# A change to a kernel

A Trainium2 kernel in raw Bass. Each change is traced through the code before it is run; then its result is given, and at the end why.

## The inputs

From the reference program:

~~~python
kernel_name = 'mk_gnn_resnorm_d2_gnn_r8_86a6dd'
~~~

The reference program's inputs, by name, type and shape:

~~~text
x: float32 [6250, 48]
src: int32 [200000]
dst: int32 [200000]
edge_attr_40: float32 [200000, 40]
edge_weight: float32 [200000]
node_type_119: int32 [6250]
node_vec: float32 [6250]
L1_gnn_W1: float32 [48, 40]
L1_gnn_b1: float32 [48]
L1_gnn_W2: float32 [48, 48]
L1_gnn_b2: float32 [48]
L1_gnn_emb: float32 [119, 32]
L1_gnn_adaptW: float32 [32, 32]
L1_gnn_gamma: float32 [48]
L1_gnn_beta: float32 [48]
~~~

## The kernel

This version passes the check below. Parts that the changes do not touch are left out, as marked.

~~~python
from contextlib import ExitStack, contextmanager
from math import pi
import concourse.bass as bass
from concourse import mybir
F32 = mybir.dt.float32
BF16 = mybir.dt.bfloat16
F16 = mybir.dt.float16
I32 = mybir.dt.int32
U32 = mybir.dt.uint32
ALU = mybir.AluOpType
ACT = mybir.ActivationFunctionType
AX = mybir.AxisListType.X
# ... lines 13 to 24 left out
def gnn(nc, x, src, dst, edge_attr, edge_weight, node_type, node_vec, W1, b1, W2, b2, emb, adaptW, gamma, beta, out):
# ... lines 26 to 37 left out
    with ExitStack() as ctx:
# ... lines 39 to 67 left out
        NWIN = 49
        PROP = 24
        W0 = NWIN - PROP
# ... lines 71 to 81 left out
        WT = 32
# ... lines 83 to 93 left out
        assert 2 * W0 == ND and FILLED < W0
# ... lines 95 to 272 left out
        def index_edges(pair_k, pair_b, zero, win, io_k, dst_sb, src_sb, ew, et, zt, s_edges, s_zt, s_zd, s_degT):
            with ExitStack() as c:
# ... lines 275 to 328 left out
                with nc.Block() as block:
# ... lines 330 to 371 left out
                    def _(pool):
# ... lines 373 to 383 left out
                        win.pool_start(pool)
# ... lines 385 to 515 left out
                            nc.vector.tensor_tensor(combo[:, :, :], dl[:, :, :], f_i[:, :, :], ALU.add).then_inc(s_pair, 1)
                            if 1 <= g < NG - 1:
                                types(g + 1)
                        nc.vector.drain().then_inc(s_deg, 1)
                        nc.vector.tensor_reduce(bad[:, 2:3], degp[:, :, :].rearrange("p c d -> p (c d)"), AX, ALU.add)
                        nc.vector.drain().then_inc(s_bad, 1)
                        dve.wait_ge(s_badT, 1)
                        nc.vector.tensor_reduce(flags[:, 2:3], bad_row[:, 0:2], AX, ALU.add)
                        nc.vector.tensor_scalar(flags[:, 0:1], bad_row[:, 2:3], float(E), None, ALU.not_equal)
        def edge_windows(c):
            CT = 8
            chunks = [(a, min(a + CT, WT)) for a in range(0, WT, CT)]
            pairs_of = lambda q: (chunks[q][1] - chunks[q][0]) // 2
            assert WT % CT == 0 and len(chunks) % 2 == 0
            MC = len(chunks)
            NW = 19
            kwin = sb("w_kwin", [P, WT], I32, c)
            cwin = sb("w_cwin", [P, WT], F32, c)
            attr = sb("w_attr", [P, WT, R], F32, c)
            attrT = sb("w_attrT", [2 * R, CT // 2, P], F32, c)
            hid = sb("w_hid", [2 * H + 1, CT // 2, P], F32, c)
            f_i = sb("w_fi", [P, 5, WT], I32, c)
            d_f = sb("w_df", [P, WT], F32, c)
            base_e = sb("w_basee", [P, WT], F32, c)
            same = sb("w_same", [P, WT], BF16, c)
            diag = sb("w_diag", [P, P], BF16, c)
            before = sb("w_before", [P, P], BF16, c)
            label = sb("w_label", [P, 1], F32, c)
            held = sb("w_held", [P, 1], F32, c)
            whole = sb("w_whole", [P, 1], F32, c)
            carry = sb("w_carry", [P, NB], F32, c)
            firsts = sb("w_firsts", [P, NB], F32, c)
            off_b = sb("w_offb", [P, NB], BF16, c)
            ahead = sb("w_ahead", [P, 1], F32, c)
            meta = sb("w_meta", [P, WT, 3], F32, c)
            inv = sb("w_inv", [P, WT], F32, c)
            sx = sb("w_sx", [P, WT], F32, c)
            sxb = sb("w_sxb", [P, WT], BF16, c)
            dcol = sb("w_dcol", [P, 1], F32, c)
            home = sb("w_home", [P, WT], F32, c)
            rcol = sb("w_rcol", [P, 1], F32, c)
            io_s = sb("w_ios", [P, NB, WT], BF16, c)
            cont = sb("w_cont", [P, NB, WT], BF16, c)
            go_on = sb("w_goon", [P, WT], BF16, c)
            oh = sb("w_oh", [P, NB, WT], BF16, c)
            run = sb("w_run", [P, NB, WT], BF16, c)
            tot = sb("w_tot", [P, NB], BF16, c)
            to_here = sb("w_tohere", [P, P], BF16, c)
            rk = sb("w_rk", [P, NB, WT], BF16, c)
            rank = sb("w_rank", [P, WT], F32, c)
            rmax = sb("w_rmax", [P, 1], F32, c)
            pos = sb("w_pos", [P, WT], F32, c)
            slot = sb("w_slot", [P, WT], U32, c)
            pay = sb("w_pay", [P, WT, PW], F32, c)
            pT = ps("w_pT", [P, 512], c=c)
            pH = ps("w_pH", [P, 512], c=c)
            pG = ps("w_pG", [P, 2, 512], c=c)
            pR = ps("w_pR", [P, 512], c=c)
            seed = dram("seed", [CT * P, 4])
            s_init, s_kf, s_win, s_attr = sem("w_init"), sem("w_kf"), sem("w_win"), sem("w_attr")
            s_T, s_aT, s_h, s_hid, s_g = sem("w_T"), sem("w_aT"), sem("w_h"), sem("w_hid"), sem("w_g")
            s_pay, s_free = sem("w_pay"), sem("w_free")
            s_sc = [sem(f"w_sc{q}") for q in range(MC)]
            s_diag, s_lab, s_tot, s_off, s_offb, s_ch = sem("w_diag"), sem("w_lab"), sem("w_tot"), sem("w_off"), sem("w_offb"), sem("w_ch")
            s_pe, s_pool, s_sp = sem("w_pe"), sem("w_pool"), sem("w_sp")
            last_n = chunks[-1][1] - chunks[-1][0]
            def load_keys(sp, w):
                at = sp.value_load(block_at[0:1, bass.ds(w, 1)], min_val=0, max_val=E - WE)
                sp.wait_ge(s_kf, w + 1)
                sp.sem_inc(s_sp, 1)
                sp.dma_start(kwin[:, :], keyT[bass.ds(at, WE)].rearrange("(p j) -> p j", p=P)).then_inc(s_win, 16)
                sp.dma_start(cwin[:, :], cwT[bass.ds(at, WE)].rearrange("(p j) -> p j", p=P)).then_inc(s_win, 16)
                return at
            def load_attr(sp, w, at):
                sp.wait_ge(s_T, w * MC + MC)
                sp.sem_inc(s_sp, 1)
                sp.dma_start(attr[:, :, :], edge_attr[bass.ds(at, WE), :].rearrange("(p j) f -> p j f", p=P)).then_inc(s_attr, 16)
            def pool_start(pool):
                pool.wait_ge(s_init, 1)
                for n in range(last_n):
# ... lines 596 to 602 stand in the diff
                    for t in range(a, b):
                        if before_each:
# ... lines 605 to 614 stand in the diff
                pe.sem_inc(s_T, MC)
                pe.sem_inc(s_h, 1)
                pe.sem_inc(s_g, 1)
            def transposes(pe, w, q):
                if q == 0:
                    pe.wait_ge(s_attr, w * 16 + 16)
                    pe.sem_inc(s_pe, 1)
                pe.wait_ge(s_aT, w * MC + q + 1)
                pe.sem_inc(s_pe, 1)
                for i in range(pairs_of(q)):
                    t = chunks[q][0] + 2 * i
                    x_ = nc.tensor.transpose(pT[0:2 * R, i * P:(i + 1) * P], attr[:, t:t + 2, :].rearrange("p t f -> p (t f)"), ident[:, :])
                x_.then_inc(s_T, 1)
            def hidden(pe, w, q):
                n = pairs_of(q)
                pe.wait_ge(s_aT, w * MC + q + 2)
                pe.wait_ge(s_hid, w * MC + q + 1)
                pe.sem_inc(s_pe, 1)
                nc.tensor.matmul(pH[0:2 * H, 0:n * P], w1T2[:, :],
                                 attrT[:, 0:n, :].rearrange("r t e -> r (t e)")).then_inc(s_h, 1)
            def gates(pe, w, q):
                pe.wait_ge(s_hid, w * MC + q + 2)
                pe.wait_ge(s_pay, w * MC + q + 1)
                pe.sem_inc(s_pe, 1)
                for i in range(pairs_of(q)):
                    x_ = nc.tensor.matmul(pG[:, q % 2, i * 2 * H:(i + 1) * 2 * H], hid[:, i, :], w2T2[:, :])
                x_.then_inc(s_g, 1)
            def pe_parts(pe, w, n):
                if 2 <= n < MC + 2:
                    gates(pe, w, n - 2)
                if 1 <= n < MC + 1:
                    hidden(pe, w, n - 1)
                if n < MC:
                    transposes(pe, w, n)
            def labels(pe, w):
                pe.wait_ge(s_diag, w + 1)
                nc.tensor.matmul(pR[:, P:2 * P], ones_w[:, :], diag[:, :]).then_inc(s_lab, 1)
            def offsets(pe, w):
                pe.wait_ge(s_tot, w + 1)
                nc.tensor.matmul(pR[:, 0:NB], before[:, :], tot[:, :]).then_inc(s_off, 1)
            def act_offsets(act, w):
                act.wait_ge(s_off, w + 1)
                nc.scalar.activation(off_b[:, :], pR[:, 0:NB], ACT.Copy).then_inc(s_offb, 1)
            def act_start(act):
                act.wait_ge(s_init, 1)
                nc.scalar.activation(hid[:, :, :].rearrange("h t e -> h (t e)"),
                                     ones[0:2 * H + 1, 0:1].to_broadcast([2 * H + 1, CT // 2 * P]), ACT.Copy).then_inc(s_hid, 1)
                act.wait_ge(s_hid, 1)
                act.sem_inc(s_aT, 1)
            def act_parts(act, w, n):
                if 1 <= n < MC + 1:
                    q = n - 1
                    m = pairs_of(q)
                    act.wait_ge(s_h, w * MC + q + 2)
                    act.wait_ge(s_g, w * MC + q + 1)
                    nc.scalar.activation(hid[0:2 * H, 0:m, :].rearrange("h t e -> h (t e)"), pH[0:2 * H, 0:m * P],
                                         ACT.Silu, bias=b1c2[:, :]).then_inc(s_hid, 1)
                if n < MC:
                    m = pairs_of(n)
                    act.wait_ge(s_T, w * MC + n + 1 + MC)
                    act.wait_ge(s_h, w * MC + n + 1)
                    nc.scalar.activation(attrT[:, 0:m, :].rearrange("r t e -> r (t e)"), pT[0:2 * R, 0:m * P],
                                         ACT.Copy).then_inc(s_aT, 1)
            def dve_start(dve):
                nc.vector.memset(pay[:, :, :], 0.0)
                nc.vector.memset(slot[:, :], 0)
                nc.vector.memset(go_on[:, :], 0.0)
                nc.vector.memset(dcol[:, :], 0.0)
                nc.vector.memset(rtop[:, :], 0.0)
                nc.vector.memset(dtop[:, :], 0.0)
                nc.vector.memset(held[:, :], -1.0)
                nc.vector.memset(carry[:, :], 0.0)
                nc.vector.tensor_scalar(to_here[:, :], above_b[:, :], last_p[:, :], None, ALU.add)
                nc.vector.drain().then_inc(s_init, 1)
                dve.sem_inc(s_kf, 1)
                dve.sem_inc(s_pay, 2)
            def window_chain(dve, w, done):
                chain = Chain(dve, s_ch, w * NW)
                chain.n = done
                return chain
            def fields(dve, w):
                step = window_chain(dve, w, 0)
                dve.wait_ge(s_win, w * 32 + 32)
                nc.vector.tensor_copy(meta[:, :, 0:1], cwin[:, :].unsqueeze(2))
                nc.vector.tensor_scalar(f_i[:, 1, :], kwin[:, :], 20, None, ALU.logical_shift_right)
                nc.vector.tensor_scalar(f_i[:, 0, :], kwin[:, :], 7, 63, ALU.logical_shift_right, ALU.bitwise_and)
                nc.vector.tensor_scalar(f_i[:, 2, :], kwin[:, :], P - 1, None, ALU.bitwise_and)
                step(nc.vector.tensor_scalar(f_i[:, 3, :], kwin[:, :], 13, P - 1, ALU.logical_shift_right, ALU.bitwise_and))
                dve.sem_inc(s_kf, 1)
                nc.vector.tensor_copy(rcol[:, :], repeated[:, bass.ds(w, 1)])
                nc.vector.tensor_scalar(f_i[:, 4, :], f_i[:, 1, :], float(-(-65536 // DG)), None, ALU.mult)
                step(nc.vector.tensor_copy(d_f[:, :], f_i[:, 1, :]))
                step(nc.vector.tensor_scalar(diag[:, :], ident_b[:, :], d_f[:, 0:1], None, ALU.mult))
                dve.sem_inc(s_diag, 1)
                nc.vector.tensor_tensor(label[:, :], held[:, :], d_f[:, WT - 1:WT], ALU.subtract)
                nc.vector.tensor_scalar(sx[:, :], f_i[:, 0, :], rcol[:, :], None, ALU.add)
                nc.vector.tensor_scalar(f_i[:, 4, :], f_i[:, 4, :], 16, None, ALU.logical_shift_right)
                nc.vector.tensor_tensor(go_on[:, 1:WT], d_f[:, 1:WT], d_f[:, 0:WT - 1], ALU.is_equal)
                nc.vector.tensor_scalar(same[:, :], d_f[:, :], d_f[:, 0:1], None, ALU.is_equal)
                step(nc.vector.tensor_tensor(ahead[:, :], d_f[:, WT - 1:WT], dcol[:, :], ALU.subtract))
                nc.vector.scalar_tensor_tensor(label[:, :], label[:, :], last_p[:, :], d_f[:, WT - 1:WT], ALU.mult, ALU.add)
                nc.vector.tensor_scalar(meta[:, :, 1:3], f_i[:, 2:4, :].rearrange("p c t -> p t c"), 1.0, None, ALU.add)
                nc.vector.tensor_copy(sxb[:, :], sx[:, :])
                nc.vector.scalar_tensor_tensor(base_e[:, :], f_i[:, 4, :], float(NB * DG * P - DG), d_f[:, :], ALU.mult, ALU.add)
                nc.vector.tensor_scalar(home[:, :], sx[:, :], HOME, -float(DG), ALU.mult, ALU.add)
                nc.vector.tensor_scalar(dcol[:, :], dcol[:, :], 1.0, None, ALU.add)
                nc.vector.tensor_tensor(dtop[:, :], dtop[:, :], ahead[:, :], ALU.max)
                step(nc.vector.tensor_copy(cont[:, :, :], go_on[:, :].unsqueeze(1).to_broadcast([P, NB, WT])))
                nc.vector.tensor_copy(held[:, :], d_f[:, WT - 1:WT])
                nc.vector.tensor_tensor(whole[:, :], d_f[:, 0:1], d_f[:, WT - 1:WT], ALU.is_equal)
                nc.vector.tensor_tensor(home[:, :], home[:, :], base_e[:, :], ALU.add)
                step(nc.vector.tensor_tensor(oh[:, :, :], io_s[:, :, :], sxb[:, :].unsqueeze(1).to_broadcast([P, NB, WT]), ALU.is_equal))
                assert step.n == 6
            def counts(dve, w):
                step = window_chain(dve, w, 6)
                flat = lambda a: a[:, :, :].rearrange("p s j -> p (s j)")
                step(nc.vector.tensor_tensor_scan(flat(run), flat(cont), flat(oh), 0.0, ALU.mult, ALU.add))
                dve.wait_ge(s_lab, w + 1)
                nc.vector.scalar_tensor_tensor(before[:, :], pR[:, P:2 * P], label[:, :], to_here[:, :], ALU.is_equal, ALU.mult)
                step(nc.vector.tensor_tensor(firsts[:, :], carry[:, :], run[:, :, WT - 1], ALU.subtract))
                step(nc.vector.scalar_tensor_tensor(tot[:, :], firsts[:, :], last_p[:, :], run[:, :, WT - 1], ALU.mult, ALU.add))
                dve.sem_inc(s_tot, 1)
                assert step.n == 9
            def ranks(dve, w, part):
                step = window_chain(dve, w, {1: 9, 2: 10, 3: 13}[part])
                if part == 1:
                    dve.wait_ge(s_offb, w + 1)
                    nc.vector.scalar_tensor_tensor(carry[:, :], off_b[:, :], whole[:, :], run[:, :, WT - 1], ALU.mult, ALU.add)
                    step(nc.vector.tensor_tensor(rk[:, :, :], off_b[:, :].unsqueeze(2).to_broadcast([P, NB, WT]),
                                                 same[:, :].unsqueeze(1).to_broadcast([P, NB, WT]), ALU.mult))
                if part == 2:
                    step(nc.vector.tensor_tensor(rk[:, :, :], rk[:, :, :], run[:, :, :], ALU.add))
                    step(nc.vector.tensor_tensor(rk[:, :, :], rk[:, :, :], oh[:, :, :], ALU.mult))
                    step(nc.vector.tensor_reduce(rank[:, :], rk[:, :, :].rearrange("p s j -> p j s"), AX, ALU.add))
                if part == 3:
                    nc.vector.tensor_reduce(rmax[:, :], rank[:, :], AX, ALU.max)
                    step(nc.vector.scalar_tensor_tensor(pos[:, :], rank[:, :], float(DG), home[:, :], ALU.mult, ALU.add))
                    step(nc.vector.tensor_tensor(rtop[:, :], rtop[:, :], rmax[:, :], ALU.max))
                    assert step.n == 15
            def rows_out(dve, w, q):
                a, b = chunks[q]
                step = window_chain(dve, w, 15 + q)
                dve.wait_ge(s_g, w * MC + q + 2)
                dve.wait_ge(s_free, w * MC + q + 1)
                nc.vector.tensor_copy(pay[:, a:b, H:PW], meta[:, a:b, :])
                nc.vector.tensor_copy(slot[:, a:b], pos[:, a:b])
                step(nc.vector.tensor_tensor(pay[:, a:b, 0:H], pG[:, q % 2, 0:(b - a) * H].rearrange("p (t f) -> p t f", f=H),
                                             meta[:, a:b, 0].unsqueeze(2).to_broadcast([P, b - a, H]), ALU.mult))
                dve.sem_inc(s_pay, 1)
            win = Windows()
            win.turns, win.chunks = MC + 2, MC
            win.io_s, win.rtop, win.dtop, win.pT = io_s, rtop, dtop, pT
# ... lines 767 to 773 stand in the diff
            return win
        def adjacency(win, pair_k, pair_b, zero, io_k, s_zd, s_degT):
            NBAT = 8
            PT = GB // NBAT
            OB = 8
            with ExitStack() as c:
                ohb = sb("ohb", [P, OB, PT, P], BF16, c)
                ohk = sb("ohk", [P, OB, PT, KG], BF16, c)
                adj = sb("adj", [P, 2, NB, P], BF16, c)
                pA = ps("pA", [P, 2, 512], c=c)
                s_clear, s_turn, s_poolgo = sem("a_clear"), sem("a_turn"), sem("a_poolgo")
                s_node = sem("a_node")
                s_oh, s_grp, s_ev = sem("a_oh"), sem("a_grp"), sem("a_ev")
                s_st = [sem("a_st0"), sem("a_st1")]
                with nc.Block() as block:
                    MARKS = 2 * NBAT
                    @block.sync
                    def _(sp):
                        at_zd = 16 * DG
                        with sp.Fori(0, FILLED) as w:
                            at_w = win.load_keys(sp, w)
                            win.load_attr(sp, w, at_w)
                            sp.wait_ge(s_zd, w * 32 + at_zd)
                            sp.sem_inc(s_clear, 1)
                            for n in range(2):
                                sp.dma_start(stretch(2 * w + DG + n), zero[:, :].unsqueeze(1)).then_inc(s_zd, 16)
                        sp.wait_ge(s_zd, 16 * (DG + 2 * FILLED))
                        sp.wait_ge(s_degT, 16)
                        node_in(sp, x_sb, x, s_node)
                        sp.dma_start(gb[:, 0, :], gamma.rearrange("(o n) -> o n", o=1).to_broadcast([P, H])).then_inc(s_node, 16)
                        sp.dma_start(gb[:, 1, :], beta.rearrange("(o n) -> o n", o=1).to_broadcast([P, H])).then_inc(s_node, 16)
                        with nc.allow_non_contiguous_dma(reason="a word per node"):
                            node_in(sp, mult.rearrange("p (b o) -> p b o", o=1), node_vec.rearrange("(n o) -> n o", o=1), s_node)
                            node_in(sp, z_sb.rearrange("p (b o) -> p b o", o=1), node_type.rearrange("(n o) -> n o", o=1), s_node)
                            sp.dma_start(deg[:, :], degT.rearrange("(b p) -> p b", p=P)).then_inc(s_degT, 16)
                        with sp.Fori(FILLED, W0) as w:
                            at_w = win.load_keys(sp, w)
                            win.load_attr(sp, w, at_w)
                            sp.sem_inc(s_clear, 1)
                        sp.wait_ge(s_degT, 32)
# ... lines 814 to 825 stand in the diff
                        def one_hots(D, b):
                            at = bass.ds(D * GB + b * PT, PT)
                            dve.wait_ge(s_grp, D * (2 * NBAT) + 2 * b + 2)
                            nc.vector.tensor_tensor(ohb[:, b % OB, :, :].rearrange("p q (a t) -> p q a t", t=2), twos(P),
                                                    pair_b[:, at, :].unsqueeze(2).to_broadcast([P, PT, P // 2, 2]), ALU.is_equal)
                            last = nc.vector.tensor_tensor(ohk[:, b % OB, :, :].rearrange("p q (a t) -> p q a t", t=2), twos(KG),
                                                           pair_k[:, at, :].unsqueeze(2).to_broadcast([P, PT, KG // 2, 2]), ALU.is_equal)
                            last.then_inc(s_oh, 1)
                        with dve.Fori(0, W0) as w:
                            for turn in range(MARKS):
                                one_hots(2 * w + turn // NBAT, turn % NBAT)
                                if turn == 0:
                                    win.fields(dve, w)
                                if turn == 3:
                                    win.counts(dve, w)
                                if 8 <= turn < 11:
                                    win.ranks(dve, w, turn - 7)
                                if 11 <= turn < 15:
                                    win.rows_out(dve, w, turn - 11)
                    @block.tensor
                    def _(pe):
                        pe.sem_inc(s_grp, 2 * OB)
                        def batch(D, b):
                            pe.wait_ge(s_oh, D * NBAT + b + 1)
                            pe.sem_inc(s_turn, 1)
                            for g in range(2):
                                n = 2 * b + g
                                pe.wait_ge(s_ev, D * (2 * NBAT) + n + 1)
                                for j in range(PT // 2):
                                    m = nc.tensor.matmul(pA[:, n % 2, j * KG:(j + 1) * KG], ohb[:, b % OB, g * (PT // 2) + j, :],
                                                         ohk[:, b % OB, g * (PT // 2) + j, :])
                                m.then_inc(s_grp, 1)
                        with pe.Fori(0, W0) as w:
                            for turn in range(MARKS):
                                batch(2 * w + turn // NBAT, turn % NBAT)
                                if turn % 2 and turn // 2 < win.turns:
                                    win.pe_parts(pe, w, turn // 2)
                                if turn == 0:
                                    win.labels(pe, w)
                                if turn == 4:
                                    win.offsets(pe, w)
                        pe.sem_inc(s_turn, 2 * MARKS)
                    @block.scalar
                    def _(act):
                        for u in range(2):
                            act.dma_start(adjT[u, :, 0:P], zero[:, 0:P // 2].bitcast(BF16)).then_inc(s_st[u], 16)
                        act.sem_inc(s_ev, 2)
                        def block_out(D, u, it, parts):
                            for n in range(2 * NBAT):
                                act.wait_ge(s_grp, D * (2 * NBAT) + n + 1 + 2 * OB)
                                if n == 0:
                                    act.wait_ge(s_st[u], it * 16 + 16)
                                nc.scalar.activation(adj[:, u, :, n * PT:(n + 1) * PT].rearrange("p s (j d) -> p s j d", d=GR),
                                                     pA[:, n % 2, 0:PT // 2 * KG].rearrange("p (j s d) -> p s j d", s=NB, d=GR), ACT.Copy).then_inc(s_ev, 1)
                                if n % 2:
                                    parts(n // 2)
                            act.wait_ge(s_ev, D * (2 * NBAT) + 2 * NBAT + 2)
                            act.dma_start(adjT[bass.ds(D, 1), :, :].rearrange("o p f -> p (o f)"),
                                          adj[:, u, :, :].rearrange("p s d -> p (s d)")).then_inc(s_st[u], 16)
                        with act.Fori(0, W0) as w:
                            for u in range(2):
                                def parts(b):
                                    turn = u * NBAT + b
                                    if turn % 2 and turn // 2 < win.turns:
                                        win.act_parts(act, w, turn // 2)
                                    if turn == 4:
                                        win.act_offsets(act, w)
                                block_out(2 * w + u, u, w, parts)
                        for u in range(2):
                            act.wait_ge(s_st[u], 16 * (ND // 2 + 1))
        def split(dve, parts, rest, step):
            step(nc.vector.tensor_scalar(parts[0], rest, 1.0, None, ALU.mult))
            step(nc.vector.tensor_tensor(rest, rest, parts[0], ALU.subtract))
            step(nc.vector.tensor_scalar(parts[1], rest, 1.0, None, ALU.mult))
            step(nc.vector.tensor_tensor(parts[2], rest, parts[1], ALU.subtract))
        def layer_norm_parts(name, t, tmp):
            s_var, s_std = sem(name + "_var"), sem(name + "_std")
            wide = lambda a: a[:, :].unsqueeze(2).to_broadcast([P, NB, H])
            def vector(dve):
                nc.vector.tensor_reduce(s1[:, :], t, AX, ALU.add)
                nc.vector.drain()
                nc.vector.tensor_scalar(s1[:, :], s1[:, :], 1.0 / H, None, ALU.mult)
                nc.vector.drain()
                nc.vector.tensor_tensor(t, t, wide(s1), ALU.subtract)
                nc.vector.drain()
                nc.vector.tensor_tensor(tmp, t, t, ALU.mult)
                nc.vector.drain()
                nc.vector.tensor_reduce(s2[:, :], tmp, AX, ALU.add).then_inc(s_var, 1)
                dve.wait_ge(s_std, 1)
                nc.vector.reciprocal(s2[:, :], s1[:, :])
                nc.vector.drain()
                nc.vector.tensor_tensor(t, t, wide(s2), ALU.mult)
                nc.vector.drain()
            def scalar(act):
                act.wait_ge(s_var, 1)
                nc.scalar.activation(s1[:, :], s2[:, :], ACT.Sqrt, bias=epsc[:, :], scale=1.0 / H).then_inc(s_std, 1)
            return vector, scalar
        def propagate(win, h_all):
            MD = 5
            NM = ND // MD
            assert NM * STEPS // 2 == PROP + 1 and NM % 2 == 0
            halves = [(0, 3), (3, 5)]
            H3 = 3 * H
            with ExitStack() as c:
                adj = sb("p_adj", [P, MD, NB * P], BF16, c)
                parts = sb("p_parts", [P, NB, 3, H], BF16, c)
                nparts = sb("p_nparts", [P, ND, 3, H], BF16, c)
                g_all = sb("p_g", [P, ND, H], F32, c)
                dinv = sb("p_dinv", [P, ND], F32, c)
                dinv02 = sb("p_dinv02", [P, ND], F32, c)
                root = sb("p_root", [P, ND], F32, c)
                rest = sb("p_rest", [P, 3, H], F32, c)
                acc = sb("p_acc", [P, 3, H], F32, c)
                pL = ps("pL", [P, 2, 512], c=c)
                s_dv, s_ds = sem("p_dv"), sem("p_ds")
                s_A = [sem(f"p_A{q}") for q in range(MD)]
                s_pz = sem("p_pz")
                s_upd = [sem("p_upd0"), sem("p_upd1")]
                s_gp = sem("p_gp")
                s_ch, s_gone, s_spgo = sem("p_ch"), sem("p_gone"), sem("p_spgo")
                wide = lambda a, n: a.unsqueeze(2).to_broadcast([P, n, H])
                NCH = 18
                TURNS0 = 4
                cuts = ((0, 13), (13, 25), (25, 37), (37, NB))
                TURN = 2 * MD * len(cuts)
                s_turn, s_spgo2 = sem("p_turn"), sem("p_poolgo")
                def iterations(eng, body, before=None, after=None):
                    half = NM // 2
                    def turns(k, m2, w):
                        for v in range(2):
                            body(k * NM + 2 * m2 + v, (2 * m2 + v) * MD, v, w)
                    with eng.Fori(0, STEPS - 1) as k:
                        if before:
                            before(k)
                        with eng.Fori(0, half) as m2:
                            turns(k, m2, k * half + m2 + W0)
                        if after:
                            after(k)
                    if before:
                        before(STEPS - 1)
                    with eng.Fori(0, half - 1) as m2:
                        turns(STEPS - 1, m2, m2 + ((STEPS - 1) * half + W0))
                    turns(STEPS - 1, half - 1, None)
                with nc.Block() as block:
                    @block.sync
                    def _(sp):
                        def body(it, D, v, w):
                            for q in range(MD):
                                sp.wait_ge(s_pz, it * MD + q + 1)
                                sp.sem_inc(s_spgo, 1)
                                sp.dma_start(adj[:, q, :], adjT[bass.ds(D + q, 1), :, :].rearrange("o p f -> p (o f)")).then_inc(s_A[q], 16)
                                if w is not None and v == 0 and q == 0:
                                    at = win.load_keys(sp, w)
                                    win.load_attr(sp, w, at)
# ... lines 980 to 985 stand in the diff
                                pool.sem_inc(s_spgo2, 1)
                            win.scatter(pool, w, in_step)
                        win.pool_end(pool)
                    @block.tensor
                    def _(pe):
                        pe.sem_inc(s_pz, MD)
                        def before(k):
                            pe.wait_ge(s_gp, k + 1)
                            pe.sem_inc(s_gone, 1)
                        def body(it, D, v, w):
                            piece = 0
                            for q in range(MD):
                                half = 0 if q < halves[0][1] else 1
                                o = q - halves[half][0]
                                pe.wait_ge(s_A[q], it * 16 + 16)
                                if o == 0:
                                    pe.wait_ge(s_upd[half], it + 1)
                                for a, b in cuts:
                                    pe.sem_inc(s_turn, 1)
                                    for n in range(a, b):
                                        x_ = nc.tensor.matmul(pL[:, half, o * H3:(o + 1) * H3], adj[:, q, n * P:(n + 1) * P],
                                                              parts[:, n, :, :].rearrange("p t f -> p (t f)"), start=n == 0, stop=n == NB - 1)
                                    if b == NB:
                                        x_.then_inc(s_pz, 1)
                                    if w is not None and piece % 5 == 0 and piece // 5 < TURNS0:
                                        turn = piece // 5 + v * TURNS0
                                        if turn < win.turns:
                                            win.pe_parts(pe, w, turn)
                                    if w is not None and v == 0 and piece == 3:
                                        win.labels(pe, w)
                                    if w is not None and v == 0 and piece == 10:
                                        win.offsets(pe, w)
                                    piece += 1
                        iterations(pe, body, before=before)
                    @block.scalar
                    def _(act):
                        act.wait_ge(s_dv, 1)
                        nc.scalar.activation(root[:, :], root[:, :], ACT.Sqrt).then_inc(s_ds, 1)
                        with act.Fori(W0, NWIN) as w:
                            for turn in range(win.turns):
                                win.act_parts(act, w, turn)
                                if turn == 2:
                                    win.act_offsets(act, w)
                    @block.vector
                    def _(dve):
                        nc.vector.tensor_scalar(root[:, :], deg[:, :], 1.0, None, ALU.add).then_inc(s_dv, 1)
                        nc.vector.memset(g_all[:, ND - 1, :], 0.0)
                        dve.wait_ge(s_ds, 1)
                        nc.vector.reciprocal(dinv[:, :], root[:, :])
                        nc.vector.drain()
                        nc.vector.tensor_scalar(dinv02[:, :], dinv[:, :], 1.0 - ALPHA, None, ALU.mult)
                        nc.vector.tensor_tensor(g_all[:, 0:NB, :], x_sb[:, :, :], wide(dinv[:, 0:NB], NB), ALU.mult)
                        nc.vector.drain()
                        nc.vector.tensor_copy(h_all[:, :, :], g_all[:, :, :])
                        nc.vector.drain()
                        split(dve, [parts[:, :, t, :] for t in range(3)], h_all[:, 0:NB, :], lambda i: nc.vector.drain())
                        nc.vector.drain().then_inc(s_gp, 1)
                        dve.sem_inc(s_upd[0], 1)
                        dve.sem_inc(s_upd[1], 1)
                        def update(it, D, step, half):
                            a, b = halves[half]
                            n = b - a
                            at = bass.ds(D + a, n)
                            dve.wait_ge(s_pz, it * MD + b + MD)
                            step(nc.vector.tensor_reduce(acc[:, 0:n, :], pL[:, half, 0:n * H3].rearrange("p (d t f) -> p d f t", t=3, f=H), AX, ALU.add))
                            dve.sem_inc(s_upd[half], 1)
                            step(nc.vector.tensor_tensor(acc[:, 0:n, :], acc[:, 0:n, :], g_all[:, at, :], ALU.add))
                            step(nc.vector.tensor_tensor(acc[:, 0:n, :], acc[:, 0:n, :], wide(dinv02[:, at], n), ALU.mult))
                            step(nc.vector.scalar_tensor_tensor(h_all[:, at, :], x_all[:, at, :], ALPHA, acc[:, 0:n, :], ALU.mult, ALU.add))
                            step(nc.vector.tensor_tensor(rest[:, 0:n, :], h_all[:, at, :], wide(dinv[:, at], n), ALU.mult))
                            nc.vector.tensor_scalar(g_all[:, at, :], rest[:, 0:n, :], 1.0, None, ALU.mult)
                            split(dve, [nparts[:, at, t, :] for t in range(3)], rest[:, 0:n, :], step)
                        def body(it, D, v, w):
                            step = Chain(dve, s_ch, it * NCH)
                            if w is None:
                                update(it, D, step, 0)
                            elif v == 0:
                                win.fields(dve, w)
                                win.counts(dve, w)
                                for part in (1, 2, 3):
# ... lines 1066 to 1080 left out
        def convolve(agg, dst_h, h_all, spare):
            with ExitStack() as c:
# ... lines 1083 to 1134 left out
                def source_blocks(eng, body):
                    for k in range(UN * NCK):
                        body(0, k, k, False)
                    with eng.Fori(1, TRI) as it:
# ... lines 1139 to 1149 left out
                with nc.Block() as block:
                    @block.sync
                    def _(sp):
# ... lines 1153 to 1183 left out
                        with sp.Fori(0, TRI) as it:
# ... lines 1185 to 1520 left out
        def general_path():
            with ExitStack() as c:
# ... lines 1523 to 1542 left out
                def add_pass(name, table, W, key, other, messages):
                    s_free = sem(name + "_free")
# ... lines 1545 to 1557 left out
                    with nc.Block() as block:
                        @block.gpsimd
                        def _(pool):
                            pool.sem_inc(s_free, 1)
                            with pool.Fori(0, ST) as t:
# ... lines 1563 to 1576 left out
                                pool.sem_inc(s_free, 1)
                        @block.vector
                        def _(dve):
                            with dve.Fori(0, ST) as t:
                                step = Chain(dve, s_v, t * NV)
                                dve.wait_ge(s_free, t + 1)
# ... lines 1583 to 1609 left out
                        def _(pe):
                            with pe.Fori(0, ST) as t:
# ... lines 1612 to 1625 left out
                        if messages:
                            @block.sync
                            def _(sp):
                                tiles = edge_attr.rearrange("(p j) f -> p j f", p=SP_)
                                with sp.Fori(0, ST) as t:
                                    sp.wait_ge(s_free, t + 1)
                                    sp.dma_start(attr[:, :], tiles[:, bass.ds(t, 1), :].rearrange("p o f -> p (o f)")).then_inc(s_attr, 16)
                            @block.scalar
                            def _(act):
                                nc.scalar.activation(hid[:, :], ones[0:H + 1, 0:SP_], ACT.Copy).then_inc(s_hc, 1)
                                act.wait_ge(s_hc, 1)
                                with act.Fori(0, ST) as t:
# ... lines 1638 to 1677 left out
                with nc.Fori(0, STEPS):
# ... lines 1679 to 1720 left out
~~~

## The check

Each version is built for the chip and then run in the instruction-level simulator with its race detector on. The run must end, and the outputs must be finite and agree with the reference within bounds. A version can fail by a data race, a semaphore race, a deadlock, NaN or inf, wrong values, a read of memory that it has not written, or a refusal by the build. The simulator fills memory that was never written with NaN and refuses most reads of bytes that still belong to an earlier tile.

## Change 1, to the kernel above

~~~diff
--- before.py
+++ after.py
@@ -596,7 +596,12 @@
                     pool.dma_start(seed[n * P:(n + 1) * P, :], ones[:, 0:4]).then_inc(s_sc[MC - 1], 16)
                 pool.wait_ge(s_sc[MC - 1], 16 * last_n)
                 pool.sem_inc(s_free, MC - 1)
-            def scatter(pool, w, before_each=None):
+            def release(pool, w, q):
+                v = (q - 1) % MC
+                n = 16 * (chunks[v][1] - chunks[v][0])
+                pool.wait_ge(s_sc[v], w * n + n)
+                pool.sem_inc(s_free, 1)
+            def scatter(pool, w, before_each=None, released=False):
                 for q, (a, b) in enumerate(chunks):
                     pool.wait_ge(s_pay, w * MC + q + 3)
                     pool.sem_inc(s_pool, 1)
@@ -605,10 +610,8 @@
                             before_each(t)
                         pool.indirect_dma_start(slotT, bass.IndirectOffsetOnAxis(ap=slot[:, t:t + 1], axis=0), pay[:, t, :], None,
                                                 bounds_check=SLOTS - 1, oob_is_err=False).then_inc(s_sc[q], 16)
-                    v = (q - 1) % MC
-                    n = 16 * (chunks[v][1] - chunks[v][0])
-                    pool.wait_ge(s_sc[v], w * n + n)
-                    pool.sem_inc(s_free, 1)
+                    if q or not released:
+                        release(pool, w, q)
             def pool_end(pool):
                 pool.wait_ge(s_sc[MC - 1], 16 * last_n * (NWIN + 1))
             def pe_start(pe):
@@ -767,7 +770,7 @@
             win.labels, win.act_offsets = labels, act_offsets
             win.pG, win.pR = pG, pR
             win.load_keys, win.load_attr = load_keys, load_attr
-            win.pool_start, win.scatter, win.pool_end = pool_start, scatter, pool_end
+            win.pool_start, win.scatter, win.release, win.pool_end = pool_start, scatter, release, pool_end
             win.pe_start, win.pe_parts, win.offsets = pe_start, pe_parts, offsets
             win.act_start, win.act_parts = act_start, act_parts
             win.dve_start, win.fields, win.counts, win.ranks, win.rows_out = dve_start, fields, counts, ranks, rows_out
@@ -814,12 +817,13 @@
                         sp.wait_ge(s_node, 16 * 8)
                     @block.gpsimd
                     def _(pool):
-                        with pool.Fori(0, W0) as w:
+                        with pool.Fori(0, W0 - 1) as w:
                             pool.wait_ge(s_clear, w + 1)
                             def in_single(t):
                                 pool.wait_ge(s_turn, w * MARKS + (10 + t * MARKS // WT))
                                 pool.sem_inc(s_poolgo, 1)
                             win.scatter(pool, w, in_single)
+                        win.release(pool, W0 - 1, 0)
                     @block.vector
                     def _(dve):
                         twos = lambda n: io_k[:, 0:n].rearrange("p (a t) -> p a t", t=2).unsqueeze(1).to_broadcast([P, PT, n // 2, 2])
@@ -980,6 +984,7 @@
                         iterations(sp, body)
                     @block.gpsimd
                     def _(pool):
+                        win.scatter(pool, W0 - 1, released=True)
                         with pool.Fori(W0, NWIN) as w:
                             def in_step(t):
                                 pool.wait_ge(s_turn, (w - W0) * TURN + (17 + t * TURN // WT))
~~~

### Trace

1. The diff, hunk by hunk.
- Hunk 1: the tail of `scatter` becomes `release(pool, w, q)`, touching `s_sc[v]` and `s_free`. `scatter` gains `released=False`.
- Hunk 2: the tail becomes `if q or not released: release(pool, w, q)`.
- Hunk 3: `win.release` is stored.
- Hunk 4: the adjacency pool loop runs over `Fori(0, W0 - 1)`, followed by `win.release(pool, W0 - 1, 0)`. It touches the semaphores `s_clear`, `s_turn`, `s_poolgo`, `s_pay`, `s_pool`, `s_sc[0..3]` and `s_free`.
- Hunk 5: the propagate pool body begins with `win.scatter(pool, W0 - 1, released=True)`, touching `slot`, `pay`, `slotT`, `s_pay`, `s_pool`, `s_sc[0..3]` and `s_free`.

2. Constants. `NWIN = 49` and `PROP = 24` give W0 = 25. `WT = 32` and `CT = 8` give MC = 4 chunks of 8 columns, so n = 128 for each v. `NBAT = 8` gives MARKS = 16. Window 24 is the moved one.

3. `release` as a function. For q = 0, v = (0-1) % 4 = 3; for q = 1, 2, 3, v = 0, 1, 2. The values equal the old inline lines. `chunks` and `MC` are bound in the enclosing function. `s_sc` is a list of four semaphores, and `release` is defined before the `win.` assignment that names it. With `released` at its default, every q releases as before.

4. Does the `s_free` count still serve `rows_out` for window 24? `pool_start` adds 3. Window 0 brings it to 7. Windows 0..22 bring it to 3 + 92 = 95. Window 23 gives 96 (chunk 3 of window 22 landed), 97 (chunk 0 of 23), 98 and 99 (chunks 1 and 2 of 23). The new `release(pool, 24, 0)` gives 100. `rows_out(dve, 24, q)` waits `s_free` >= 24*4+q+1, that is 97, 98, 99 and 100. All four are reached without any scatter of window 24, so the vector engine leaves its loop.

5. Does each level still protect the right bytes? 97 guards `pay[:, 0:8]` and `slot[:, 0:8]`, and it follows `s_sc[0]` >= 23*128+128 = 3072, exactly windows 0..23 of chunk 0. 100 guards columns 24:32 and follows `s_sc[3]` >= 24*128+128 = 3200. That semaphore holds 128 from the seeds plus 24*128 = 3072 from windows 0..23, giving 3200. Full totals are awaited, so no partial DMA completion can satisfy them, and window 24's increments to `s_sc[3]` are not yet issued. Nothing is overwritten early.

6. Can the pool hang in adjacency? The last paced window is 23. At t = 31 it waits `s_turn` >= 23*16 + 10 + 15 = 393, met when PE begins batch index 8 of window 24 (24*16 = 384, plus 9). That batch needs `s_oh` from vector turn 8, which comes before the `rows_out` calls of turns 11..14. The vector engine at turn 11 can therefore wait for the pool without holding back the mark the pool needs. Window 24's old mark of 409 exceeded PE's 400 and needed the trailing `pe.sem_inc(s_turn, 2 * MARKS)`. That add is now merely surplus.

7. The removed loop trip took waits with it: `s_clear` >= 25, the `s_turn` marks, `s_pay` >= 99..102, and `s_sc[0..2]` >= 3200. The `s_pay` and `s_sc` waits return in the moved call. `s_clear` does not: could the scatter into `slotT` meet a zeroing DMA? The sync engine runs `sp.wait_ge(s_zd, 16 * (DG + 2 * FILLED))` after its last `stretch` write, before its block ends, and trips from FILLED on only raise `s_clear`. `s_zd` at its full total means the zeros have landed. The moved scatter sits in a later `nc.Block()`, whose start follows the end of this one, and sync has passed that wait by then. The clear is ordered.

8. The moved scatter's first reads. It waits `s_pay` >= 24*4+q+3 = 99, 100, 101, 102. `dve_start` gives 2 and windows 0..24 give 100, so 102 stands before the propagate block. The bytes are window 24's: `rows_out` wrote both `pay` halves and `slot`, and `dve.sem_inc(s_pay, 1)` comes after `step(...)` on the last write. `Chain` itself is unseen, but its use here is unchanged. `pay` and `slot` come from the long-lived window context that propagate already uses, so the new propagate tensors cannot lie over them.

9. Release order in the moved scatter. q = 0 issues 8 indirect DMAs and does not release, since step 5 counted that one. q = 1 issues 8, waits `s_sc[0]` >= 3200, then `s_free` = 101; q = 2 gives 102 and q = 3 gives 103. A second release at q = 0 would have let window 25 overwrite too early; `if q or not released` prevents it.

10. Vector in propagate, window 25: `rows_out` q = 0 waits `s_free` >= 101, so it writes columns 0:8 only after their window 24 scatter has landed. q = 1 and 2 wait for 102 and 103. q = 3 waits for 104, from the loop's window 25 q = 0, which awaits `s_sc[3]` >= 25*128+128 = 3328, that is 128 + 25*128. `fields` and `ranks` of window 25 write `meta`, `pos` and others, none of which the scatter reads.

11. Could the unpaced scatter deadlock? It has no `before_each`, and its waits are on already-met `s_pay` and its own DMAs. Window 25, q = 0 then waits `s_pay` >= 103, given by the vector after 101, which is supplied. The chain is 24 scatter, `rows_out(25,0)`, 25 scatter, with no back edge. PE marks (`p_turn`) start at zero, and loop trip w = 25 still waits for 17 and up. `gates(25, 0)` waits `s_pay` >= 101, already held.

12. Outstanding work on the software queue: chunk q waits for chunk q-1, so at most 16 indirect DMAs are in flight, the same bound `scatter` has in every window. At the head nothing older remains, since step 5 drained window 23. Descriptor carveout pressure gains no higher bound, though pacing is gone for 32 DMAs.

13. Last trips. Windows 25..48 run as before. `pool_end` waits `s_sc[3]` >= 128*50 = 6400; the seed plus 49 windows gives 50 groups. The window set is complete: 0..23, 24, 25..48, each once.

14. Is `slotT` read between adjacency and propagate? The code between the calls is left out. The printed split runs windows up to 48 inside propagate, so any proper reader of the full table comes after it. The old code also had no `s_sc[3]` wait for window 24's chunk 3 before the block boundary. Python ints for `w` give constants in `w * n + n`, and no operand form changes.

15. Weighing. No count falls short and no buffer is freed early. The riskiest new access is the read of `pay` and `slot` for window 24 a block later, against window 25's `rows_out` writes. It is closed by `dve.wait_ge(s_free, w * MC + q + 1)` at 101 with the skipped q = 0 release. What remains is the unseen code between the blocks. The forecast is that the version passes.

Verdict before the run: it passes the check (chance of passing: 91 in 100).

### Result

The version passed the check. It also gave the right result on a Trainium2 chip.

## Why change 1 passed

A near version deadlocked:

~~~text
DeadlockException: Deadlock detected!
simulate(): machine quiescent with 9 timeline(s) still parked — deadlock:
  Core 0: PL waits for ACT, ACT waits for PE, PE waits for DVE, DVE waits for PL.
  The program has branches, so an instruction said to be still to come may never run.
  Core 0: PL is stuck at I-2359 (EventSemaphore): barrier_Pool_Activation_PE_DVE_SP_gather (Sem96) is 1 and must be >= 4. ACT I-2350 (Drain) would add 1, but comes 9 instructions after I-2330, where ACT is stuck; 154 more instructions would add to it.
[cut]
~~~

From that version to this one:

~~~diff
--- before.py
+++ after.py
@@ -597,5 +597,10 @@
                 pool.wait_ge(s_sc[MC - 1], 16 * last_n)
                 pool.sem_inc(s_free, MC - 1)
-            def scatter(pool, w, before_each=None):
+            def release(pool, w, q):
+                v = (q - 1) % MC
+                n = 16 * (chunks[v][1] - chunks[v][0])
+                pool.wait_ge(s_sc[v], w * n + n)
+                pool.sem_inc(s_free, 1)
+            def scatter(pool, w, before_each=None, released=False):
                 for q, (a, b) in enumerate(chunks):
                     pool.wait_ge(s_pay, w * MC + q + 3)
@@ -606,8 +611,6 @@
                         pool.indirect_dma_start(slotT, bass.IndirectOffsetOnAxis(ap=slot[:, t:t + 1], axis=0), pay[:, t, :], None,
                                                 bounds_check=SLOTS - 1, oob_is_err=False).then_inc(s_sc[q], 16)
-                    v = (q - 1) % MC
-                    n = 16 * (chunks[v][1] - chunks[v][0])
-                    pool.wait_ge(s_sc[v], w * n + n)
-                    pool.sem_inc(s_free, 1)
+                    if q or not released:
+                        release(pool, w, q)
             def pool_end(pool):
                 pool.wait_ge(s_sc[MC - 1], 16 * last_n * (NWIN + 1))
@@ -768,5 +771,5 @@
             win.pG, win.pR = pG, pR
             win.load_keys, win.load_attr = load_keys, load_attr
-            win.pool_start, win.scatter, win.pool_end = pool_start, scatter, pool_end
+            win.pool_start, win.scatter, win.release, win.pool_end = pool_start, scatter, release, pool_end
             win.pe_start, win.pe_parts, win.offsets = pe_start, pe_parts, offsets
             win.act_start, win.act_parts = act_start, act_parts
@@ -821,4 +824,5 @@
                                 pool.sem_inc(s_poolgo, 1)
                             win.scatter(pool, w, in_single)
+                        win.release(pool, W0 - 1, 0)
                     @block.vector
                     def _(dve):
@@ -981,5 +985,5 @@
                     @block.gpsimd
                     def _(pool):
-                        win.scatter(pool, W0 - 1)
+                        win.scatter(pool, W0 - 1, released=True)
                         with pool.Fori(W0, NWIN) as w:
                             def in_step(t):
~~~

The risk is that adjacency's vector loop still runs window 24 while its scatter now waits for the next block. `rows_out` there needs `s_free` at 97, 98, 99 and 100. `pool_start` gives 3 and windows 0 to 23 give 96, so the count stops at 99. `win.release(pool, W0 - 1, 0)` adds the hundredth, after `s_sc[3]` reaches 3200: 128 from the seeds and 3072 from 24 windows.

The near version lacked that call. Its increment came only from chunk 0 of `win.scatter(pool, W0 - 1)` in propagate, behind the barrier. The message fits: PL is parked at `barrier_Pool_Activation_PE_DVE_SP_gather`, and "DVE waits for PL". It does not name DVE's wait; likely it is `dve.wait_ge(s_free, w * MC + q + 1)` for q = 3. That holds back turn 15's one-hots, so PE starves on `s_oh` and ACT likely on `s_grp`.

`if q or not released:` keeps the release from being counted twice. A second one would bring `s_free` to 101 before window 24's chunk 0 landed, and `rows_out(25, 0)` could overwrite `pay` and `slot` under the scatter (not run).

The deciding rule comes from the code's counts: a wait in one block cannot depend on an increment behind that block's closing barrier. The message shows that barrier.

The trace in hindsight. The forecast was right. Step 4 decided it, by counting to 99 and then 100; steps 5, 9 and 10 recount correctly as well.

Step 7 is false in "trips from FILLED on only raise `s_clear`": those trips also call `win.load_keys` and `win.load_attr`. They issue no `stretch` write, so its conclusion about the clearing stands.

Step 8 rested on the unprinted `Chain`, and step 14 on unprinted code between the two blocks. The pass shows no fault there in the run made, and the chip gave the right result. Step 7 also assumed an ordering between blocks; the near version's message shows the gather barrier it relied on.

To carry over. When a pipelined consumer's last trip moves past a block barrier, recount each credit the producer still needs before the barrier, and supply the missing one there exactly once, after the completion it stands for.
